# A change to a kernel

A Trainium2 kernel in raw Bass. Each change is traced through the code before it is run; then its result is given, and at the end why.

## The inputs

The reference program's inputs, by name, type and shape:

~~~text
L0_attn_x: float32 [1, 4096, 256]
L0_attn_ln1_g: float32 [256]
L0_attn_ln1_b: float32 [256]
L0_attn_Wqkv: float32 [256, 768]
L0_attn_bqkv: float32 [768]
L0_attn_Wo: float32 [256, 256]
L0_attn_bo: float32 [256]
L0_attn_ln2_g: float32 [256]
L0_attn_ln2_b: float32 [256]
L0_attn_W1: float32 [256, 1024]
L0_attn_b1: float32 [1024]
L0_attn_W2: float32 [1024, 256]
L0_attn_b2: float32 [256]
L0_ffn_rw: float32 [8, 256]
L0_ffn_rb: float32 [8]
L0_ffn_w1: float32 [8, 256, 1024]
L0_ffn_b1: float32 [8, 1024]
L0_ffn_w2: float32 [8, 1024, 256]
L0_ffn_b2: float32 [8, 256]
L0_ffn_sw1: float32 [256, 1024]
L0_ffn_sb1: float32 [1024]
L0_ffn_sw2: float32 [1024, 256]
L0_ffn_sb2: float32 [256]
~~~

## The kernel

This version passes the check below. Parts that the changes do not touch are left out, as marked.

~~~python
import numpy as np
import concourse.bass as bass
from concourse import mybir
from contextlib import ExitStack
F32, BF16, I32 = mybir.dt.float32, mybir.dt.bfloat16, mybir.dt.int32
F32R = mybir.dt.float32r
ACT, ALU, AX = mybir.ActivationFunctionType, mybir.AluOpType, mybir.AxisListType
P = 128
N, D = 4096, 256
H, HD = 16, 16
F, E = 1024, 8
NT = N // P
CH = 512
NC = N // CH
TPC = CH // P
EPS = 1e-5
def root_steps(nc, dve, made, out, var, root, t):
    sem, n = made
    steps = (lambda: nc.vector.reciprocal(out, root),
             lambda: nc.vector.tensor_tensor(t, out, out, ALU.mult),
             lambda: nc.vector.tensor_tensor(t, t, var, ALU.mult),
             lambda: nc.vector.tensor_scalar(t, t, -0.5, 1.5, ALU.mult, ALU.add),
             lambda: nc.vector.tensor_tensor(out, out, t, ALU.mult))
    for step in steps:
        step().then_inc(sem, 1)
        n += 1
        dve.wait_ge(sem, n)
    return n
def product(nc, out, lhs, rhs, pick_l, pick_r, n, ready=None):
    terms = [(b, l, r) for b in range(n) for l, r in ((0, 0), (0, 1), (1, 0))]
    for at, (b, l, r) in enumerate(terms):
        if ready and (l, r) == (0, 0):
            ready(b)
        mm = nc.tensor.matmul(out, pick_l(lhs[l], b), pick_r(rhs[r], b), start=(at == 0), stop=(at == len(terms) - 1))
    return mm
def project_tokens(nc, io, scratch, keep):
    x, wqkv, rwT = io["x"], io["wqkv"], io["rwT"]
    with ExitStack() as ctx:
        sb = lambda name, shape, dt=F32: ctx.enter_context(nc.sbuf_tensor("proj_" + name, shape, dt))
        sem = lambda name: ctx.enter_context(nc.semaphore("proj_" + name))
        X = XN = keep["XN"]
        XNs = sb("XNs", [P, TPC, D])
# ... lines 43 to 49 stand in the diff
        G1 = sb("G1", [P, 2, 2])
        COS = sb("COS", [P, NT, HD])
        SIN = sb("SIN", [P, NT, HD])
        QB = sb("QB", [P, 2, 2 * D])
        QC = sb("QC", [P, 2, 2 * D])
        QS = sb("QS", [P, 2, 2 * D])
        QR = sb("QR", [P, TPC, 2 * D])
        VA = sb("VA", [P, 2, H, 2 * HD])
        S1H, S1L = sb("S1H", [P, 2, F], F32R), sb("S1L", [P, 2, F], F32R)
        S2H, S2L = sb("S2H", [P, F // P, D], F32R), sb("S2L", [P, F // P, D], F32R)
        XTH, XTL = sb("XTH", [P, 2, CH], F32R), sb("XTL", [P, 2, CH], F32R)
        SB1 = sb("SB1", [P, F // P])
# ... lines 62 to 69 stand in the diff
        MV = sb("MV", [P, NT, 2])
        SD = sb("SD", [P, NT])
        VE = sb("VE", [P, NT])
        TN = sb("TN", [P, NT])
        R1 = sb("R1", [P, NT])
        MV2 = sb("MV2", [P, NT, 2])
        SD2 = sb("SD2", [P, NT])
        R2 = sb("R2", [P, NT])
        B2 = sb("B2", [P, NT])
        ident = keep["ident"]
        LG = keep["LG"]
        ps = ctx.enter_context(nc.psum_tensor("psA", [P, 8, CH], F32))
# ... lines 82 to 87 stand in the diff
        h_ps, h_act, y_ps, y_taken, y_out = sem("h_ps"), sem("h_act"), sem("y_ps"), sem("y_taken"), sem("y_out")
        qk_ps, qk_biased, v_ps, v_biased = sem("qk_ps"), sem("qk_biased"), sem("v_ps"), sem("v_biased")
        cosed, sined, rotated = sem("cosed"), sem("sined"), sem("rotated")
        qt_ps, part1, rest1, part2, part3 = sem("qt_ps"), sem("part1"), sem("rest1"), sem("part2"), sem("part3")
        va_ok = sem("va_ok")
        v_out, p_out = [sem("v_out0"), sem("v_out1")], [sem(f"p_out{u}") for u in range(4)]
        consts, first_part = sem("consts"), sem("first_part")
        x_in = [sem(f"x_in{c}") for c in range(NC // 2)]
        xv = x.rearrange("o (t p) d -> p (o t) d", p=P)
        with nc.Block() as block:
            @block.sync
# ... lines 99 to 105 stand in the diff
                                 (BQ[:, :], io["bqkv"].rearrange("(a n) -> a n", a=1).broadcast_to([P, 3 * D])),
                                 (RB[:, :], io["rb"].rearrange("(a n) -> a n", a=1).broadcast_to([P, E])),
                                 (G1[:, 0, :], io["ln1_g"].rearrange("(k p) -> p k", p=P)),
                                 (G1[:, 1, :], io["ln1_b"].rearrange("(k p) -> p k", p=P)),
                                 (SB1[:, :], io["sb1"].rearrange("(f p) -> p f", p=P)),
                                 (SB2[:, :], io["sb2"].rearrange("(a n) -> a n", a=1).broadcast_to([P, D]))):
                    sp.dma_start(dst, src, allow_slow_non_contiguous=True).then_inc(w_in, 16)
                sp.dma_start(QR[:, :, :].rearrange("p a b -> p (a b)").rearrange("p (k f) -> p k f", k=2),
                             io["sw1"].rearrange("(k p) f -> p k f", p=P)).then_inc(s1_in, 16)
                for buf, half in ((QB, 0), (QC, 1)):
                    sp.dma_start(buf[:, :, :].rearrange("p a b -> p (a b)").rearrange("p (f d) -> p f d", d=D),
                                 io["sw2"].rearrange("(h f p) d -> h p f d", p=P, h=2)[half, :, :, :]).then_inc(s2_in, 16)
                with sp.Fori(0, NC) as c:
                    col = sp.snap(c * CH)
                    for j in range(TPC):
                        sp.wait_ge(v_biased, TPC * c + j + 1)
                        sp.dma_start(scratch["v"].rearrange("(t p) n -> p t n", p=P)[:, bass.ds(TPC * c + j, 1), :],
                                     VA[:, j % 2, :, :].rearrange("p h d -> p (h d)").rearrange("p (a n) -> p a n", a=1)).then_inc(v_out[j % 2], 16)
                    for u in range(4):
                        sp.wait_ge(part3, 4 * (c + 1) + u + 1)
                        if u == 0:
                            sp.sem_inc(first_part, 1)
                        sp.dma_start(scratch["qkp"].rearrange("s (u p) n -> u p s n", u=4)[u, :, :, bass.ds(col, CH)],
                                     PT[:, u, :, :]).then_inc(p_out[u], 16)
                    sp.wait_ge(y_taken, 4 * (c + 2))
                    sp.dma_start(scratch["ysh"].rearrange("(t p) d -> p t d", p=P)[:, bass.ds(TPC * c, TPC), :], YS[:, :, :]).then_inc(y_out, 16)
                sp.wait_ge(y_out, 16 * (NC + 1))
                for half in range(2):
                    sp.wait_ge(v_out[half], 16 * (NT // 2 + 1))
                for u in range(4):
                    sp.wait_ge(p_out[u], 16 * (NC + 1))
            @block.gpsimd
            def _(pool):
                nc.gpsimd.memset(ident[:, :], 0.0).then_inc(consts, 1)
                nc.gpsimd.memset(VA[:, :, :, :], 0.0).then_inc(consts, 1)
                pool.wait_ge(consts, 2)
# ... lines 142 to 153 stand in the diff
                        pool.wait_ge(rotated, TPC * c + j + 1)
                        nc.gpsimd.tensor_tensor(
                            QC[:, j % 2, :].rearrange("p (h d) -> p h d", d=HD),
                            QB[:, j % 2, :].rearrange("p (h d) -> p h d", d=HD),
                            COS[:, bass.ds(TPC * c + j, 1), :].broadcast_to([P, 2 * H, HD]), ALU.mult).then_inc(cosed, 1)
            @block.vector
            def _(dve):
                dve.sem_inc(rotated, 2)
                dve.sem_inc(rest1, 2)
                dve.sem_inc(qt_ps, 4)
                dve.sem_inc(part3, 4)
                dve.sem_inc(y_taken, 4)
                dve.sem_inc(y_out, 16)
                dve.sem_inc(v_out[0], 16)
                dve.sem_inc(v_out[1], 16)
                for c in range(NC):
                    dve.wait_ge(x_in[c // 2], 32)
                    for t in range(TPC * c, TPC * (c + 1)):
                        nc.vector.bn_stats(ST[:, t, :], X[:, t, :]).then_inc(stats, 1)
                for t in range(NT):
                    dve.wait_ge(stats, t + 1)
                    nc.vector.bn_aggr(MV[:, t, :], ST[:, t, :]).then_inc(std, 1)
                dve.wait_ge(std, NT)
                nc.vector.tensor_scalar(VE[:, :], MV[:, :, 1], EPS, None, ALU.add).then_inc(std, 1)
                dve.wait_ge(rstd, 1)
                root_steps(nc, dve, (rstd, 1), R1[:, :], VE[:, :], SD[:, :], TN[:, :])
                for t in range(NT):
                    nc.vector.tensor_scalar(XN[:, t, :], X[:, t, :], MV[:, t, 0:1], R1[:, t:t + 1],
                                            ALU.subtract, ALU.mult).then_inc(xn_ready, 1)
                for t in range(NT):
                    dve.wait_ge(xn_ready, t + 1)
                    nc.vector.bn_stats(ST[:, t, :], XN[:, t, :]).then_inc(stats2, 1)
                for t in range(NT):
                    dve.wait_ge(stats2, t + 1)
                    nc.vector.bn_aggr(MV2[:, t, :], ST[:, t, :]).then_inc(std2, 1)
                dve.wait_ge(std2, NT)
                nc.vector.tensor_scalar(VE[:, :], MV2[:, :, 1], EPS, None, ALU.add).then_inc(std2, 1)
# ... lines 191 to 199 stand in the diff
                    nc.vector.tensor_tensor(QR[:, j, :], QC[:, j % 2, :], QS[:, j % 2, :], ALU.add).then_inc(rotated, 1)
                def cut(src, slots, hi, lo, n, count, ready, made_hi, made_lo):
                    for b in range(n + 1):
                        if b < n:
                            if ready is h_act:
                                dve.wait_ge(ready, count + b + 1)
                            nc.vector.tensor_copy(hi[:, b, :], src[:, b % slots, :]).then_inc(made_hi, 1)
# ... lines 207 to 212 stand in the diff
                            dve.wait_ge(xt_ready, 4 * c + 2)
                            cut(XT, 2, XTH, XTL, 2, 2 * c, xt_ready, x_hi, x_lo)
                        dve.wait_ge(qk_ps, TPC * c + j + 1)
                        dve.wait_ge(rotated, TPC * c + j + 1)
                        nc.vector.tensor_tensor(QB[:, j % 2, :], ps[:, QKB + j % 2, :], BQ[:, 0:2 * D], ALU.add).then_inc(qk_biased, 1)
                        dve.wait_ge(v_ps, TPC * c + j + 1)
                        dve.wait_ge(v_out[j % 2], 16 * (2 * c + j // 2 + 1))
                        nc.vector.tensor_tensor(VA[:, j % 2, :, 0:HD],
                                                ps[:, VB + j % 2, 0:D].rearrange("p (h d) -> p h d", d=HD),
                                                BQ[:, 2 * D:3 * D].rearrange("p (h d) -> p h d", d=HD), ALU.add).then_inc(v_biased, 1)
                        nc.vector.tensor_tensor(LG[:, bass.ds(TPC * c + j, 1), :].rearrange("p a e -> p (a e)"),
                                                ps[:, VB + j % 2, D:D + E], RB[:, :], ALU.add).then_inc(keep["routed"], 1)
                        dve.wait_ge(qk_biased, TPC * c + j + 1)
                        qb = QB[:, j % 2, :].rearrange("p (h d) -> p h d", d=HD)
                        qs = QS[:, j % 2, :].rearrange("p (h d) -> p h d", d=HD)
                        for lo, hi in ((0, HD // 2), (HD // 2, 0)):
                            nc.vector.tensor_tensor(qs[:, :, lo:lo + HD // 2], qb[:, :, hi:hi + HD // 2],
                                                    SIN[:, bass.ds(TPC * c + j, 1), lo:lo + HD // 2].broadcast_to([P, 2 * H, HD // 2]),
                                                    ALU.mult).then_inc(sined, 1)
                        if j == 0:
                            dve.wait_ge(qt_ps, 4 * (c + 1))
                        if j > 0:
                            rotate(c, j - 1)
# ... lines 236 to 241 stand in the diff
                                dve.wait_ge(part3, 4 * (c + 1))
                            else:
                                dve.wait_ge(part3, 4 * (c + 1) + u - 1)
                            nc.vector.tensor_tensor(RS[:, u % 2, :], ps[:, QTB + u % 2, :], PT[:, u, 0, :], ALU.subtract).then_inc(rest1, 1)
                        if u > 0:
                            dve.wait_ge(part2, 4 * c + u)
                            nc.vector.tensor_tensor(PT[:, u - 1, 2, :], RS[:, (u - 1) % 2, :], PT[:, u - 1, 1, :],
                                                    ALU.subtract).then_inc(part3, 1)
                        if u > 0:
                            dve.wait_ge(y_ps, TPC * c + u)
                            if u == 1:
                                dve.wait_ge(y_out, 16 * (c + 1))
                            nc.vector.tensor_tensor(YS[:, u - 1, :], ps[:, VB + (u - 1) % 2, 0:D], SB2[:, :], ALU.add).then_inc(y_taken, 1)
            @block.scalar
            def _(act):
                for u in range(4):
# ... lines 258 to 272 stand in the diff
                        nc.scalar.activation(XNN[:, j, :], XN[:, bass.ds(t + j, 1), :].rearrange("p a n -> p (a n)"),
                                             ACT.Identity, scale=R2[:, bass.ds(t + j, 1)], bias=B2[:, bass.ds(t + j, 1)]).then_inc(chunk_in, 1)
                def take(c):
                    for k in range(2):
                        act.wait_ge(xposed, 4 * c + k + 1)
                        nc.scalar.activation(XT[:, k, :], ps[:, TB + k, :], ACT.Copy).then_inc(xt_ready, 1)
                    for k in range(2):
                        act.wait_ge(xposed, 4 * c + k + 3)
                        nc.scalar.activation(NX[:, k, :], ps[:, QKB + k, :], ACT.Identity, scale=G1[:, 0, k:k + 1],
                                             bias=G1[:, 1, k:k + 1]).then_inc(xt_ready, 1)
                stage(0)
                take(0)
                with act.Fori(0, NC) as c:
                    stage((c + 1) % NC * TPC)
                    for f in range(FBK):
                        act.wait_ge(h_ps, FBK * c + f + 1)
                        if f >= 4:
                            act.wait_ge(h_lo, FBK * c + f - 3)
                        nc.scalar.activation(HT[:, f % 4, :], ps[:, TB + f % 4, :], ACT.Gelu, bias=SB1[:, f:f + 1]).then_inc(h_act, 1)
                    take(c + 1)
                    for u in range(5):
                        if u < 4:
                            act.wait_ge(qt_ps, 4 * (c + 1) + u + 1)
                            act.wait_ge(p_out[u], 16 * (c + 1))
                            nc.scalar.activation(PT[:, u, 0, :], ps[:, QTB + u % 2, :], ACT.Copy).then_inc(part1, 1)
                        if u > 0:
                            act.wait_ge(rest1, 4 * c + u + 2)
                            nc.scalar.activation(PT[:, u - 1, 1, :], RS[:, (u - 1) % 2, :], ACT.Copy).then_inc(part2, 1)
            @block.tensor
            def _(pe):
                def transposes(c, hidden):
                    for v, (src, need) in enumerate(((XNs, 1), (XNN, 5))):
                        pe.wait_ge(chunk_in, 5 * c + need)
                        for k in range(2):
                            if hidden is not None:
                                pe.wait_ge(h_act, hidden - 3 + 2 * v + k)
                            for j in range(TPC):
                                mm = nc.tensor.transpose(ps[:, TB + 2 * v + k, j * P:(j + 1) * P], src[:, j, k * P:(k + 1) * P], ident[:, :])
# ... lines 311 to 339 stand in the diff
                        if f >= 4:
                            pe.wait_ge(h_act, FBK * c + f - 3)
                        product(nc, ps[:, TB + f % 4, :], (S1H, S1L), (XTH, XTL), lambda w, k: w[:, k, f * P:(f + 1) * P],
                                lambda x, k: x[:, k, :], 2).then_inc(h_ps, 1)
                    transposes(c + 1, FBK * (c + 1))
                    for j in range(TPC):
                        pe.wait_ge(rest1, 4 * c + j + 1)
                        for i in range(TPC):
                            if j == 0:
                                pe.wait_ge(rotated, TPC * c + i + 3)
                            mm = nc.tensor.transpose(ps[:, QTB + j % 2, i * P:(i + 1) * P], QR[:, i, j * P:(j + 1) * P], ident[:, :])
                        mm.then_inc(qt_ps, 1)
                        if j == 0:
                            pe.wait_ge(keep["routed"], TPC * (c + 2))
                        if j >= 2:
                            pe.wait_ge(y_taken, TPC * (c + 1) + j - 1)
                        product(nc, ps[:, VB + j % 2, 0:D], (HH, HL), (S2H, S2L), lambda h, f: h[:, f, j * P:(j + 1) * P],
                                lambda w, f: w[:, f, :], FBK,
                                (lambda f: pe.wait_ge(h_lo, FBK * c + f + 1)) if j == 0 else None).then_inc(y_ps, 1)
def routing(nc, ctx, scratch, keep, ps):
    CAP = N // E
    sb = lambda name, shape, dt=F32: ctx.enter_context(nc.sbuf_tensor("route_" + name, shape, dt))
    sem = lambda name: ctx.enter_context(nc.semaphore("route_" + name))
    LG, FB, KEPT, SLOT, TAKE = keep["LG"], keep["FB"], keep["KEPT"], keep["SLOT"], keep["TAKE"]
    W8 = sb("W8", [P, E])
    ONE = sb("ONE", [P, NT])
    TOK = sb("TOK", [P, NT])
    TOKI = sb("TOKI", [P, NT], I32)
    tri = sb("tri", [P, P], BF16)
    ones = sb("ones", [P, P], BF16)
    ZR = sb("ZR", [P, D])
    OH = [sb(f"OH{i}", [P, NT, E]) for i in range(2)]
    OHB = sb("OHB", [P, 2, NT, E], BF16)
    A = sb("A", [P, NT, E])
    B = sb("B", [P, NT, E])
    INC = sb("INC", [P, NT, E])
    POS = sb("POS", [P, NT, E])
    M = sb("M", [P, NT])
    R = [sb(f"R{i}", [P, NT]) for i in range(2)]
    PT1 = sb("PT1", [P, NT])
    PT2 = sb("PT2", [P, NT])
    USED = sb("USED", [P, E])
    OVF = sb("OVF", [P, NT])
    T2 = sb("T2", [P, NT])
    S1 = sb("S1", [P, NT])
    S2 = sb("S2", [P, NT])
    consts, cum, link, ohb, slots, sent = sem("r_consts"), sem("r_cum"), sem("r_link"), sem("r_ohb"), sem("r_slots"), sem("r_sent")
    zeroed = sem("r_zeroed")
    over_t = lambda ap: ap.rearrange("p (a e) -> p a e", a=1).broadcast_to([P, NT, E])
    over_e = lambda ap: ap.rearrange("p (t a) -> p t a", a=1).broadcast_to([P, NT, E])
    def zero_places(sp):
        sp.wait_ge(consts, 3)
        for t in range(E * CAP // P):
            sp.dma_start(scratch["xs"][t * P:(t + 1) * P, :], ZR[:, :]).then_inc(zeroed, 16)
    def constants(pool):
        nc.gpsimd.memset(tri[:, :], 1.0).then_inc(consts, 1)
        nc.gpsimd.memset(ones[:, :], 1.0).then_inc(consts, 1)
        nc.gpsimd.memset(ZR[:, :], 0.0).then_inc(consts, 1)
        pool.wait_ge(consts, 3)
        nc.gpsimd.affine_select(out=tri[:, :], in_=tri[:, :], compare_op=ALU.is_gt, fill=0.0, base=0,
                                pattern=[[1, P]], channel_multiplier=-1).then_inc(consts, 1)
        nc.gpsimd.iota(TOKI[:, :], pattern=[[P, NT]], base=0, channel_multiplier=1).then_inc(consts, 1)
    def send_rows(pool):
        pool.wait_ge(slots, 1)
        pool.wait_ge(zeroed, 16 * E * CAP // P)
        for t in range(NT):
            nc.gpsimd.indirect_dma_start(out=scratch["xs"], out_offset=bass.IndirectOffsetOnAxis(ap=SLOT[:, t:t + 1], axis=0),
                                         in_=keep["XN"][:, t, :], in_offset=None).then_inc(sent, 16)
        pool.wait_ge(sent, 16 * NT)
    def count(pe):
        for i in range(2):
            pe.wait_ge(ohb, i + 1)
            pe.wait_ge(consts, 5)
            rhs = OHB[:, i, :, :].rearrange("p t e -> p (t e)")
            nc.tensor.matmul(ps[:, 2 * i, 0:NT * E], tri[:, :], rhs, start=True, stop=True).then_inc(cum, 1)
            nc.tensor.matmul(ps[:, 2 * i + 1, 0:NT * E], ones[:, :], rhs, start=True, stop=True).then_inc(cum, 1)
    def choose(dve):
        v = nc.vector
        made = [0]
        def link_up(ins):
# ... lines 420 to 428 left out
        def places(i, out):
# ... lines 430 to 434 left out
            link_up(v.tensor_tensor(B[:, :, :], INC[:, :, :], B[:, :, :], ALU.subtract))
# ... lines 436 to 456 left out
        link_up(v.tensor_tensor(FB[:, :], OVF[:, :], T2[:, :], ALU.subtract))
# ... lines 458 to 473 left out
HG = 4
NG = H // HG
PAIRS = ((0, 0), (0, 1), (1, 0), (1, 1), (0, 2), (2, 0))
MROW = HD * len(PAIRS)
KROWS = MROW + 2 * HG
# ... lines 479 to 508 left out
def attend(nc, io, scratch, keep):
# ... lines 510 to 529 left out
    with ExitStack() as ctx:
        sb = lambda name, shape, dt=F32: ctx.enter_context(nc.sbuf_tensor("attn_" + name, shape, dt))
        sem = lambda name: ctx.enter_context(nc.semaphore("attn_" + name))
        KS = [sb(f"KS{w}", [P, HG, N], BF16) for w in range(2)]
        V = [sb(f"V{w}", [P, NT, HG * 2 * HD]) for w in range(2)]
        QS = sb("QS", [P, 4, HG, CH], BF16)
# ... lines 536 to 543 left out
        ps = ctx.enter_context(nc.psum_tensor("psB", [P, 8, CH], F32))
        PV, MB = 4, 5
        q_in = [sem(f"q_in{s}") for s in range(4)]
        kv_in = [[sem(f"kv{w}_in{c}") for c in range(NC)] for w in range(2)]
        rows_set, early, consts, masks, kones, stepped = sem("rows_set"), sem("early"), sem("consts"), sem("masks"), sem("kones"), sem("stepped")
        scored, expd, pv_done, ou_ready = sem("scored"), sem("expd"), sem("pv_done"), sem("ou_ready")
        maxed, reduced, negmax, mparts = sem("maxed"), sem("reduced"), sem("negmax"), sem("mparts")
        ou_out = [sem("ou_out0"), sem("ou_out1")]
        zero_places, constants, send_rows, count, choose = routing(nc, ctx, scratch, keep, ps)
        with nc.Block() as block:
            @block.sync
            def _(sp):
                def load_q(group, i):
                    c = steps[i % LS][1]
                    for r, (a, _) in enumerate(PAIRS):
                        sp.dma_start(QS[HD * r:HD * (r + 1), i % 4, :, :],
# ... lines 560 to 645 left out
            def _(pe):
                def max_job(reads, i, off, job, used, q_need):
# ... lines 648 to 657 left out
                    mm = nc.tensor.matmul(ps[:, bank, 0:width], QS[0:MROW, i % 4, h, j * P:(j + 1) * P],
                                          KS[w][0:MROW, h, kc * CH:kc * CH + width], start=True, stop=(kc < c))
                    if kc == c:
                        mm = nc.tensor.matmul(ps[:, bank, width - P:width], idb[:, :], mask_qk[:, :], start=False, stop=True)
                    mm.then_inc(maxed, 1)
                def max_rows(i, s, used, need):
# ... lines 664 to 666 left out
                    for j in range(TPC):
                        mm = nc.tensor.matmul(ps[MROW:KROWS, 2 * (s % 2), j * P:(j + 1) * P],
                                              MH[:, i % 4, j, :, :].rearrange("p s h -> p (s h)"), idb[:, :], start=True, stop=True)
                    mm.then_inc(scored, 1)
                def scores(g, i, k, pair):
# ... lines 672 to 682 left out
                    for b in range(2):
                        h = 2 * pair + b
                        bank = 2 * (s % 2) + b
                        mm = nc.tensor.matmul(ps[:, bank, r * P:CH], KS[w][0:KROWS, h, kb * P:(kb + 1) * P],
                                              QS[0:KROWS, i % 4, h, r * P:CH], start=True, stop=(kb < TPC * c))
                        if kb >= TPC * c:
                            mm = nc.tensor.matmul(ps[:, bank, r * P:(r + 1) * P], idb[:, :], mask_kq[:, :], start=False, stop=True)
                    mm.then_inc(scored, 1)
                def weigh(g, i, k):
# ... lines 692 to 697 left out
                    for h in range(HG):
                        mm = nc.tensor.matmul(ps[32 * h:32 * (h + 1), PV, r * P:CH], V[w][:, kb, 32 * h:32 * (h + 1)],
                                              PB[:, u % RING, h, r * P:CH], start=(k == 0), stop=(k == len(units[i]) - 1))
                    mm.then_inc(pv_done, 1)
# ... lines 702 to 733 left out
            def _(act):
                def rows(i, s, need):
                    act.wait_ge(scored, need)
                    for pair in range(2):
                        nc.scalar.activation(QS[MROW:KROWS, i % 4, 2 * pair:2 * pair + 2, :],
                                             ps[MROW:KROWS, 2 * (s % 2):2 * (s % 2) + 1, :].broadcast_to([2 * HG, 2, CH]),
                                             ACT.Copy).then_inc((rows_set, expd)[pair], 1)
                def sums(g, i):
                    act.wait_ge(pv_done, RING + g * U_PER + u_base[i + 1])
                    act.wait_ge(ou_out[i % 2], 32 * HG * (g * (LS // 2) + i // 2 + 1))
                    nc.scalar.activation(OU[:, i % 2, :], ps[:, PV, :], ACT.Copy).then_inc(ou_ready, 1)
# ... lines 745 to 766 left out
            def _(dve):
# ... lines 768 to 772 left out
                def finish(m, all_jobs, before):
# ... lines 774 to 782 left out
                    nc.vector.tensor_tensor(MH[:, slot, :, 1, :], nm, MH[:, slot, :, 0, :], ALU.subtract).then_inc(mparts, 1)
# ... lines 784 to 795 left out
def networks(nc, io, scratch, keep, kind):
# ... lines 797 to 800 left out
    with ExitStack() as ctx:
        sb = lambda name, shape, dt=F32: ctx.enter_context(nc.sbuf_tensor(f"{name}_{kind}", shape, dt))
        sem = lambda name: ctx.enter_context(nc.semaphore(f"{kind}_{name}"))
        EB = E if experts else 1
        XI = sb("XI", [P, TPC, D])
# ... lines 806 to 814 left out
        ps = ctx.enter_context(nc.psum_tensor(f"ps_{kind}", [P, 8, CH], F32))
        TB, YB, OB = 0, 4, 6
        b_in, x_in, w2_hi, w2_lo = sem("b_in"), sem("x_in"), sem("w2_hi"), sem("w2_lo")
        xposed, x_sb, x_hi, x_lo = sem("xposed"), sem("x_sb"), sem("x_hi"), sem("x_lo")
        h_ps, h_act, h_hi, h_lo = sem("h_ps"), sem("h_act"), sem("h_hi"), sem("h_lo")
        y_ps, y_taken, y_done, y_out = sem("y_ps"), sem("y_taken"), sem("y_done"), sem("y_out")
        stepped = sem("stepped")
        if experts:
            w1_in, w1_hi, w1_lo, w2_in = sem("w1_in"), sem("w1_hi"), sem("w1_lo"), sem("w2_in")
            AO, DN, AT = sb("AO", [P, 2, CH]), sb("DN", [P, 2, CH]), sb("AT", [P, 2, CH])
            RC = sb("RC", [P, CH])
            WO, BO = sb("WO", [P, 2, D]), sb("BO", [P, D])
            ST = sb("ST", [P, NT, 6])
            wo_in, den_in, inv, inv_out, ao_in = sem("wo_in"), sem("den_in"), sem("inv"), sem("inv_out"), sem("ao_in")
            at_ready, o_ps, o_sum, x1_ready, st_ready, mv_ready = sem("at"), sem("o_ps"), sem("o_sum"), sem("x1"), sem("st"), sem("mv")
        if dense:
# ... lines 831 to 833 left out
            YS, YG = sb("YS", [P, TPC, D]), sb("YG", [P, TPC, D])
            G = sb("G", [P, TPC, D])
            TI = sb("TI", [P, TPC], I32)
            xi_ready, y_sum = sem("xi"), sem("y_sum")
            index, indexed, root, product_made, ys_in, yg_in, kept, mixed, gated = sem("index"), sem("indexed"), sem("root"), sem("product"), sem("ys_in"), sem("yg_in"), sem("kept"), sem("mixed"), sem("gated")
        nb = 2 if experts else 4
        row = lambda ap, n: ap.rearrange("(a n) -> a n", a=1).broadcast_to([P, n])
        tile = lambda buf, i, j: buf[:, bass.ds(TPC * i + j, 1), :].rearrange("p a d -> p (a d)")
        quarter = lambda w, q: w[:, :, :].rearrange("p a b -> p (a b)")[:, q * KX * F // QW:(q + 1) * KX * F // QW]
        with nc.Block() as block:
            @block.sync
            def _(sp):
# ... lines 846 to 874 left out
                with sp.Fori(0, NC) as i:
# ... lines 876 to 890 left out
                    if dense:
                        sp.wait_ge(gated, i + 1)
                        sp.sem_inc(stepped, 1)
                        sp.dma_start(YS[:, :, :], scratch["ysh"].rearrange("(t p) d -> p t d", p=P)[:, bass.ds(i * TPC, TPC), :]).then_inc(ys_in, 16)
# ... lines 895 to 910 left out
            def _(pool):
                def low(raw, hi, lo, q, ready, done, need):
                    pool.wait_ge(ready, need)
                    nc.gpsimd.tensor_tensor(quarter(lo, q), quarter(raw, q), quarter(hi, q).bitcast(F32), ALU.subtract).then_inc(done, 1)
# ... lines 915 to 943 left out
            def _(pe):
                def transposes():
                    for k in range(KX):
                        for j in range(TPC):
                            mm = nc.tensor.transpose(ps[:, TB + k, j * P:(j + 1) * P], XI[:, j, k * P:(k + 1) * P], ident[:, :])
                        mm.then_inc(xposed, 1)
                pe.wait_ge(*((x_in, 16) if experts else (xi_ready, TPC)))
                transposes()
                with pe.Fori(0, NC) as i:
# ... lines 953 to 955 left out
                    for f in range(FBK):
                        pe.wait_ge(h_act, FBK * i + f + 1)
                        product(nc, ps[:, f % 4, :], (W1H, W1L), (XH, XL), lambda w, k: w[:, k, f * P:(f + 1) * P],
# ... lines 959 to 962 left out
                    if experts:
                        pe.wait_ge(at_ready, 2 * (i + 2))
                        for j in range(TPC):
# ... lines 966 to 968 left out
                            for k in range(2):
                                mm = nc.tensor.matmul(ps[:, OB + j % 2, 0:D], AT[:, k, j * P:(j + 1) * P], WO[:, k, :], start=(k == 0), stop=(k == 1))
                            mm.then_inc(o_ps, 1)
                    pe.wait_ge(w2_lo, QW * (i + 1) if experts else QW)
                    for j in range(TPC):
                        pe.wait_ge(y_taken, TPC * i + j + 1)
                        product(nc, ps[:, YB + j % 2, 0:D], (HH, HL), (W2H, W2L), lambda h, f: h[:, f, j * P:(j + 1) * P],
# ... lines 976 to 978 left out
            def _(act):
                act.sem_inc(h_act, 4)
                def high(raw, hi, q, done):
                    nc.scalar.activation(quarter(hi, q), quarter(raw, q), ACT.Copy).then_inc(done, 1)
                def evacuate(need):
                    for k in range(KX):
# ... lines 985 to 987 left out
                        else:
                            nc.scalar.activation(XF[:, k, :], ps[:, TB + k, :], ACT.Copy).then_inc(x_sb, 1)
# ... lines 990 to 1002 left out
                with act.Fori(0, NC) as i:
# ... lines 1004 to 1016 left out
                    if dense:
                        act.wait_ge(mixed, TPC * (i + 1))
                        act.wait_ge(y_done, TPC * (i + 1))
                        nc.scalar.activation(G[:, :, :], YS[:, :, :], ACT.Silu).then_inc(gated, 1)
            @block.vector
            def _(dve):
# ... lines 1023 to 1027 left out
                def center(i):
                    for j in range(TPC):
                        nc.vector.tensor_scalar(XI[:, j, :], tile(X1, i, j), tile(MV, i, j)[:, 0:1], RD[:, bass.ds(TPC * i + j, 1)],
                                                ALU.subtract, ALU.mult).then_inc(xi_ready, 1)
                def cut(src, hi, lo, n, count, ready, made_hi, made_lo):
                    for b in range(n + 1):
                        if b < n:
                            dve.wait_ge(ready, count + b + 1 + (4 if ready is h_act else 0))
                            nc.vector.tensor_copy(hi[:, b, :], src[:, b, :]).then_inc(made_hi, 1)
                        if b > 0:
                            dve.wait_ge(made_hi, count + b)
                            nc.vector.tensor_tensor(lo[:, b - 1, :], src[:, b - 1, :], hi[:, b - 1, :].bitcast(F32), ALU.subtract).then_inc(made_lo, 1)
# ... lines 1040 to 1044 left out
                cut(XF, XH, XL, KX, 0, x_sb, x_hi, x_lo)
# ... lines 1046 to 1049 left out
                with dve.Fori(0, NC) as i:
# ... lines 1051 to 1058 left out
                    cut(HT, HH, HL, FBK, FBK * i, h_act, h_hi, h_lo)
                    if dense:
# ... lines 1061 to 1065 left out
                        for j in range(TPC):
                            at = bass.ds(TPC * i + j, 1)
                            dve.wait_ge(kept, TPC * i + j + 1)
                            nc.vector.scalar_tensor_tensor(YS[:, j, :], YS[:, j, :], keep["FB"][:, at], YG[:, j, :], ALU.mult, ALU.add).then_inc(mixed, 1)
# ... lines 1070 to 1080 left out
                    cut(XF, XH, XL, KX, KX * (i + 1), x_sb, x_hi, x_lo)
# ... lines 1082 to 1109 left out
        sb = lambda name, shape, dt=F32: ctx.enter_context(nc.sbuf_tensor(name, shape, dt))
# ... lines 1111 to 1123 left out
_INS = {"x": "L0_attn_x", "ln1_g": "L0_attn_ln1_g", "ln1_b": "L0_attn_ln1_b", "wqkv": "L0_attn_Wqkv", "bqkv": "L0_attn_bqkv",
# ... lines 1125 to 1132 left out
def kernel(**inputs):
# ... lines 1134 to 1142 left out
    for short, a in arrays.items():
        feed[f"in_{short}"] = a
        io[short] = nc.dram_tensor(f"in_{short}", a.shape, mybir.dt.from_np(a.dtype), kind="ExternalInput").ap()
    io["out"] = nc.dram_tensor("out", (1, N, D), F32, kind="ExternalOutput").ap()
# ... lines 1147 to 1149 left out
~~~

## The check

Each version is built for the chip and then run in the instruction-level simulator with its race detector on. The run must end, and the outputs must be finite and agree with the reference within bounds. A version can fail by a data race, a semaphore race, a deadlock, NaN or inf, wrong values, a read of memory that it has not written, or a refusal by the build. The simulator fills memory that was never written with NaN and refuses most reads of bytes that still belong to an earlier tile.

## Change 1, to the kernel above

~~~diff
--- before.py
+++ after.py
@@ -43,7 +43,8 @@
         XNN = sb("XNN", [P, TPC, D])
         XT = sb("XT", [P, 2, CH])
         NX = sb("NX", [P, 2, CH])
-        W = sb("W", [P, 2, 3 * D])
+        NXH, NXL = sb("NXH", [P, 2, CH], F32R), sb("NXL", [P, 2, CH], F32R)
+        WH, WL = sb("WH", [P, 2, 3 * D], F32R), sb("WL", [P, 2, 3 * D], F32R)
         RW = sb("RW", [P, 2, E])
         BQ = sb("BQ", [P, 3 * D])
         RB = sb("RB", [P, E])
@@ -62,8 +63,13 @@
         SB2 = sb("SB2", [P, D])
         HT = sb("HT", [P, 4, CH])
         HH, HL = sb("HH", [P, F // P, CH], F32R), sb("HL", [P, F // P, CH], F32R)
-        RAW = [QR[:, q, :] for q in range(4)] + [buf[:, q, :] for buf in (QB, QC) for q in range(2)]
         YS = sb("YS", [P, TPC, D])
+        flat = lambda w: w[:, :, :].rearrange("p a b -> p (a b)")
+        pieces = lambda w, n, size=CH: [w[:, q * size:(q + 1) * size] for q in range(n)]
+        WRAW = [flat(buf)[:, 0:3 * D] for buf in (QS, YS)]
+        RAW = pieces(WRAW[0], 2, 3 * D // 2) + pieces(WRAW[1], 2, 3 * D // 2) + pieces(flat(QR), 4) + pieces(flat(QB), 2) + pieces(flat(QC), 2)
+        HIGH = pieces(flat(WH), 4, 3 * D // 2) + pieces(flat(S1H), 4) + pieces(flat(S2H), 4)
+        LOW = pieces(flat(WL), 4, 3 * D // 2) + pieces(flat(S1L), 4) + pieces(flat(S2L), 4)
         PT = sb("PT", [P, 4, 3, CH], BF16)
         RS = sb("RS", [P, 2, CH])
         ST = sb("ST", [P, NT, 6])
@@ -82,6 +88,7 @@
         TB, QKB, VB, QTB = 0, 2, 4, 6
         FBK = F // P
         s1_in, s2_in, s_hi, s_lo, x_hi, x_lo, h_hi, h_lo = [sem(n) for n in ("s1_in", "s2_in", "s_hi", "s_lo", "x_hi", "x_lo", "h_hi", "h_lo")]
+        nx_hi, nx_lo = sem("nx_hi"), sem("nx_lo")
         w_in, stats, std, rstd = sem("w_in"), sem("stats"), sem("std"), sem("rstd")
         xn_ready, stats2, std2, rstd2 = sem("xn_ready"), sem("stats2"), sem("std2"), sem("rstd2")
         chunk_in, xposed, xt_ready = sem("chunk_in"), sem("xposed"), sem("xt_ready")
@@ -99,7 +106,8 @@
             def _(sp):
                 for c in range(NC):
                     sp.dma_start(X[:, TPC * c:TPC * (c + 1), :], xv[:, TPC * c:TPC * (c + 1), :]).then_inc(x_in[c // 2], 16)
-                for dst, src in ((W[:, :, :], wqkv.rearrange("(k p) n -> p k n", p=P)),
+                for dst, src in ((WRAW[0], wqkv[0:P, :]),
+                                 (WRAW[1], wqkv[P:2 * P, :]),
                                  (RW[:, :, :], rwT.rearrange("(k p) n -> p k n", p=P)),
                                  (COS[:, :, :], io["cos"].rearrange("(t p) d -> p t d", p=P)),
                                  (SIN[:, :, :], io["sin"].rearrange("(t p) d -> p t d", p=P)),
@@ -142,12 +150,10 @@
                 nc.gpsimd.affine_select(out=ident[:, :], in_=ident[:, :], compare_op=ALU.not_equal, fill=1.0,
                                         base=0, pattern=[[-1, P]], channel_multiplier=1).then_inc(va_ok, 1)
                 nc.gpsimd.memset(VA[:, :, :, HD:HD + 1], 1.0).then_inc(va_ok, 1)
-                for q in range(8):
-                    flat = lambda w: w[:, :, :].rearrange("p a b -> p (a b)")[:, q % 4 * CH:(q % 4 + 1) * CH]
+                for q in range(len(RAW)):
                     pool.wait_ge(s_hi, q + 1)
-                    nc.gpsimd.tensor_tensor(flat((S1L, S2L)[q // 4]), RAW[q],
-                                            flat((S1H, S2H)[q // 4]).bitcast(F32), ALU.subtract).then_inc(s_lo, 1)
-                pool.wait_ge(w_in, 16 * 10)
+                    nc.gpsimd.tensor_tensor(LOW[q], RAW[q], HIGH[q].bitcast(F32), ALU.subtract).then_inc(s_lo, 1)
+                pool.wait_ge(w_in, 16 * 11)
                 with pool.Fori(0, NC) as c:
                     for j in range(TPC):
                         pool.wait_ge(qk_biased, TPC * c + j + 1)
@@ -191,9 +197,9 @@
                 dve.wait_ge(rstd2, 1)
                 root_steps(nc, dve, (rstd2, 1), R2[:, :], VE[:, :], SD2[:, :], TN[:, :])
                 nc.vector.scalar_tensor_tensor(B2[:, :], MV2[:, :, 0], -1.0, R2[:, :], ALU.mult, ALU.mult).then_inc(rstd2, 1)
-                dve.wait_ge(w_in, 16 * 10)
+                dve.wait_ge(w_in, 16 * 11)
                 dve.wait_ge(va_ok, 2)
-                dve.wait_ge(s_lo, 8)
+                dve.wait_ge(s_lo, len(RAW))
                 def rotate(c, j):
                     dve.wait_ge(cosed, TPC * c + j + 1)
                     dve.wait_ge(sined, 2 * (TPC * c + j + 1))
@@ -207,6 +213,8 @@
                         if b > 0:
                             dve.wait_ge(made_hi, count + b)
                             nc.vector.tensor_tensor(lo[:, b - 1, :], src[:, (b - 1) % slots, :], hi[:, b - 1, :].bitcast(F32), ALU.subtract).then_inc(made_lo, 1)
+                dve.wait_ge(xt_ready, 4)
+                cut(NX, 2, NXH, NXL, 2, 0, xt_ready, nx_hi, nx_lo)
                 with dve.Fori(0, NC) as c:
                     for j in range(TPC):
                         if j == 2:
@@ -236,6 +244,9 @@
                     rotate(c, TPC - 1)
                     cut(HT, 4, HH, HL, FBK, FBK * c, h_act, h_hi, h_lo)
                     for u in range(5):
+                        if u == 2:
+                            dve.wait_ge(xt_ready, 4 * c + 8)
+                            cut(NX, 2, NXH, NXL, 2, 2 * (c + 1), xt_ready, nx_hi, nx_lo)
                         if u < 4:
                             dve.wait_ge(part1, 4 * c + u + 1)
                             if u < 2:
@@ -258,15 +269,14 @@
                     act.sem_inc(p_out[u], 16)
                 act.wait_ge(std, NT + 1)
                 nc.scalar.activation(SD[:, :], VE[:, :], ACT.Sqrt).then_inc(rstd, 1)
-                for q in range(8):
-                    flat = lambda w: w[:, :, :].rearrange("p a b -> p (a b)")[:, q % 4 * CH:(q % 4 + 1) * CH]
-                    if q % 4 == 0:
-                        act.wait_ge((s1_in, s2_in)[q // 4], 16 * (1 + q // 4))
-                    nc.scalar.activation(flat((S1H, S2H)[q // 4]), RAW[q], ACT.Copy).then_inc(s_hi, 1)
+                for q in range(len(RAW)):
+                    if q in (0, 4, 8):
+                        act.wait_ge(*{0: (w_in, 16 * 11), 4: (s1_in, 16), 8: (s2_in, 32)}[q])
+                    nc.scalar.activation(HIGH[q], RAW[q], ACT.Copy).then_inc(s_hi, 1)
                 act.wait_ge(std2, NT + 1)
                 nc.scalar.activation(SD2[:, :], VE[:, :], ACT.Sqrt).then_inc(rstd2, 1)
                 act.wait_ge(rstd2, 7)
-                act.wait_ge(w_in, 16 * 10)
+                act.wait_ge(w_in, 16 * 11)
                 def stage(t):
                     nc.scalar.activation(XNs[:, :, :], XN[:, bass.ds(t, TPC), :], ACT.Copy).then_inc(chunk_in, 1)
                     for j in range(TPC):
@@ -311,29 +321,29 @@
                             mm.then_inc(xposed, 1)
                 pe.sem_inc(keep["routed"], TPC)
                 pe.wait_ge(va_ok, 1)
-                pe.wait_ge(w_in, 16 * 10)
+                pe.wait_ge(w_in, 16 * 11)
                 transposes(0, None)
+                pe.wait_ge(s_lo, len(RAW))
                 with pe.Fori(0, NC) as c:
                     pe.wait_ge(xt_ready, 4 * c + 4)
+                    pe.wait_ge(nx_lo, 2 * (c + 1))
                     for j in range(TPC):
                         tok = slice(j * P, (j + 1) * P)
                         if j >= 2:
                             pe.wait_ge(qk_biased, TPC * c + j - 1)
-                        for k in range(2):
-                            mm = nc.tensor.matmul(ps[:, QKB + j % 2, :], NX[:, k, tok], W[:, k, 0:2 * D], start=(k == 0), stop=(k == 1))
-                        mm.then_inc(qk_ps, 1)
+                        product(nc, ps[:, QKB + j % 2, :], (NXH, NXL), (WH, WL), lambda x, k: x[:, k, tok],
+                                lambda w, k: w[:, k, 0:2 * D], 2).then_inc(qk_ps, 1)
                         if j == 0:
                             pe.wait_ge(y_taken, TPC * (c + 1))
                         if j >= 2:
                             pe.wait_ge(keep["routed"], TPC * (c + 1) + j - 1)
-                        for k in range(2):
-                            nc.tensor.matmul(ps[:, VB + j % 2, 0:D], NX[:, k, tok], W[:, k, 2 * D:3 * D], start=(k == 0), stop=(k == 1))
+                        product(nc, ps[:, VB + j % 2, 0:D], (NXH, NXL), (WH, WL), lambda x, k: x[:, k, tok],
+                                lambda w, k: w[:, k, 2 * D:3 * D], 2)
                         for k in range(2):
                             mm = nc.tensor.matmul(ps[:, VB + j % 2, D:D + E], XT[:, k, tok], RW[:, k, :], start=(k == 0), stop=(k == 1))
                         mm.then_inc(v_ps, 1)
                     for f in range(FBK):
                         if f == 0:
-                            pe.wait_ge(s_lo, 8)
                             pe.wait_ge(x_lo, 2 * (c + 1))
                         if f == 2:
                             pe.wait_ge(qk_biased, TPC * (c + 1))
~~~

### Trace

1. The diff, hunk by hunk.
 - Hunk 1: `W` goes. `NXH, NXL` [P,2,512] F32R and `WH, WL` [P,2,768] F32R arrive.
 - Hunk 2: `WRAW` aliases the first 768 columns of `QS` and `YS`. `RAW`, `HIGH` and `LOW` become 12-entry lists.
 - Hunk 3: semaphores `nx_hi`, `nx_lo`.
 - Hunk 4: the `wqkv` load becomes two DMAs on `w_in`.
 - Hunk 5: the Pool low-part loop runs 12 trips. `w_in` target 176.
 - Hunk 6: DVE waits `w_in` 176 and `s_lo` 12.
 - Hunk 7: a `cut` of `NX` before the DVE loop.
 - Hunk 8: a `cut` of `NX` at `u == 2`.
 - Hunk 9: the ACT high-part loop, 12 trips with waits at 0, 4 and 8.
 - Hunk 10: PE waits `s_lo` 12 before its loop and `nx_lo` inside it; the QK matmuls (banks 2, 3) and V matmuls (banks 4, 5) become `product` calls.

2. Space. Growth is 8192 B for `NXH, NXL` and 12288 - 6144 B for the weights, 14336 B in all. The proj total per partition is formed in parts.
 - XNs, XNN, XT, NX: 16384. NXH/NXL: 8192. WH/WL: 12288. Subtotal 36864.
 - RW 64, BQ 3072, RB 32, G1 16, COS and SIN 4096. Subtotal 44144.
 - QB, QC, QS 12288, QR 8192, VA 4096. Subtotal 68720.
 - S1 and S2 pairs 32768, XTH/XTL 8192, SB1 and SB2 1056. Subtotal 110736.
 - HT 8192, HH/HL 32768, YS 4096, PT 12288, RS 4096. Subtotal 172176.
 - ST to B2: 768 + 256 + 512 + 256 + 384 = 2176. Total 174352.

 The visible `keep` tensors add XN 32768, ident 512 and LG 1024, plus FB, KEPT, SLOT and TAKE, taken as [P,NT] of 4-byte elements from their indexing, 512. That gives 209168 B. The Trainium skill's SBUF page gives about 208 KiB usable on trn2, 212992 B, so 3824 B remain. The allocation of `keep` is left out, so further entries or padding cannot be excluded. A second 32 KiB token buffer in `keep` is excluded: the old total, 194832 B, would already have overflowed with it. The sum fits on what is printed, with a small margin.

3. Names and shapes. `flat` and `pieces` are defined after `QS`, `QR`, `QB`, `QC` and `YS`, as the order of the `sb` lines shows. `flat(QS)` has 1024 columns and so has `flat(YS)` (4 x 256); both admit `[:, 0:768]`. `RAW` has 2 + 2 + 4 + 2 + 2 = 12 pieces. `HIGH` has 4 of 384 (1536 = 2 x 768), 4 of 512 (S1H, 2048) and 4 of 512 (S2H, 2048). Pieces 0 and 1 pair `wqkv[0:128]` with `WH[:, 0]`; pieces 2 and 3 pair `wqkv[128:256]` with `WH[:, 1]`. Piece 8 is QB's first half with the first 512 columns of S2H, as the `sw2` DMA fills it. The mapping is right, and no printed line of `project_tokens` still names `W`.

4. The `w_in` count. The tuple list is now WRAW0, WRAW1, RW, COS, SIN, BQ, RB, G1 twice, SB1, SB2: 11 DMAs, 176. Pool, DVE, ACT (twice) and PE all wait `16 * 11`. The DMA page warns that several DMAs on one semaphore make intermediate values meaningless; only the full total is waited for here, so each wait means all have landed.

5. ACT high loop. At q=0 it waits `w_in` 176, at q=4 `s1_in` 16, at q=8 `s2_in` 32 (two DMAs of 16). Each piece's bytes are loaded before it is read. Could this block DVE? DVE needs `rstd` 1, and that Sqrt stands before the loop; `rstd2` follows the loop, which depends only on DMAs. No cycle.

6. Pool low loop. `pool.wait_ge(s_hi, q + 1)` runs 1 to 12, and `s_hi` is incremented only by ACT, in order. The subtraction takes SBUF operands only, so Pool is legal for it. For q=0 the raw data's DMA is ordered through `w_in`, then ACT, then `s_hi`. No Pool instruction of this loop reads or writes anything that another one of the loop writes, so the skew between the Q7 cores does not matter among them.

7. Reuse of `QS` and `YS`. DVE's first write of `qs` and its first write of `YS` both come after `dve.wait_ge(s_lo, len(RAW))`, 12. The twelfth increment follows all Pool reads and, through `s_hi`, all ACT reads. SP reads `YS` only after `y_taken` 4(c+2), so with the seed of 4 it follows four DVE writes. The staging bytes are free in time.

8. Weights on PE. `pe.wait_ge(s_lo, len(RAW))` stands before the Fori, after `transposes(0, None)`. Both halves of W and of S1 and S2 are therefore complete, which covers the removed `s_lo` wait at f=0. Nothing writes them later. The Pool loop needs nothing from PE, so the wait ends.

9. DVE prologue cut. `take(0)` raises `xt_ready` to 4 after both NX evacuations. DVE waits 4, copies NX block 0, copies block 1, waits `nx_hi` 1, makes lo 0, waits `nx_hi` 2, makes lo 1. `nx_lo` ends at 2. `take(0)` needs `xposed` from PE's first transposes, which need `chunk_in`, and ACT's `stage(0)` needs `rstd2` 7: 1 from ACT, 5 from `root_steps`, 1 from B2, all issued by DVE earlier. No cycle. PE at c=0 waits `nx_lo` 2: met.

10. The cut in the loop. At c, u=2, DVE waits `xt_ready` 4c+8; `take(c+1)` brings it to 4(c+2) = 4c+8. Could DVE's wait hold up something `take(c+1)` needs? ACT issues `take(c+1)` before its first `part1`, and DVE already waited `part1` 4c+1 at u=0, so the new wait is met on arrival. With count 2(c+1), the `nx_hi` waits are 2c+3 and 2c+4, matching 2 from the prologue plus 2 per trip. At c=3 they are 9 and 10, and `nx_lo` becomes 10, as PE at c=4 requires. At c=7 the cut takes the wrapped chunk and ends at 18; PE's last wait was 16.

11. Overwriting `NXH`/`NXL` at u=2 of trip c. PE's readers are the products of the same trip, j=0 to 3. DVE waited `v_ps` 4c+4 at j=3, and that increment sits on a matmul after both products. The Trainium skill's tensor page says MATMULs start and complete in program order, so all those reads are finished.

12. Overwriting `NX` in `take(c+1)`. The reader is now DVE's cut for chunk c, ending with `nx_lo` 2(c+1). ACT does not wait on `nx_lo`. It does wait `xposed` 4(c+1)+3, incremented by transposes PE issues after `pe.wait_ge(nx_lo, 2 * (c + 1))`. At c=0: `nx_lo` 2, then PE, then `xposed` 7, then the ACT write of NX. Ordered. `XT` is still read directly by PE and by the old cut, whose `x_lo` wait stays.

13. PSUM. The QK product writes 512 columns of bank 2 or 3, one bank exactly; for j>=2 it waits `qk_biased` 4c+j-1. ACT has left banks 2 and 3 by `xt_ready` 4c+4. The V product opens one group in columns 0:256 and ends it before the RW matmul's start flag in 256:264. That flag clears bits, not data, by the PSUM page, and V adds nothing afterwards.

14. Operands and values. `NXH`, `NXL`, `WH` and `WL` are written as F32R by the same instruction kinds that make XTH, XTL, S1H and S1L. The lambdas give a [128,128] slice against 512 or 256 columns. Six matmuls sum hi·hi, hi·lo and lo·hi for k=0 and 1; only lo·lo is dropped. The routing logits keep the F32 XT and RW matmul, so expert choice is not touched.

15. Weighing. No fault was met. The riskiest new access is ACT's overwrite of `NX` while DVE may still be cutting it; `pe.wait_ge(nx_lo, 2 * (c + 1))` ahead of `transposes(c + 1, ...)` closes it. What remains open is the 3824 B of room against the unprinted `keep` and, less so, precision. The forecast is a pass.

Verdict before the run: it passes the check (chance of passing: 84 in 100).

### Result

The version passed the check.

## Why change 1 passed

A near version was refused by the build:

~~~text
AssertionError: ran out of SBUF while allocating tensor proj_RS (dt.float32[128, 2, 512]); need 4096B, have 3520B (base=225824, top=229344)
  line 1155, in kernel: build(nc, io)
  line 1124, in build: project_tokens(nc, io, scratch, keep)
  line 73, in project_tokens: RS = sb("RS", [P, 2, CH])
  line 39, in <lambda>: sb = lambda name, shape, dt=F32: ctx.enter_context(nc.sbuf_tensor("proj_" + name, shape, dt))
~~~

From that version to this one (the hunks that bear on the fault; 4 others are left out):

~~~diff
--- before.py
+++ after.py
@@ -45,5 +45,4 @@
         NX = sb("NX", [P, 2, CH])
         NXH, NXL = sb("NXH", [P, 2, CH], F32R), sb("NXL", [P, 2, CH], F32R)
-        W = sb("W", [P, 2, 3 * D])
         WH, WL = sb("WH", [P, 2, 3 * D], F32R), sb("WL", [P, 2, 3 * D], F32R)
         RW = sb("RW", [P, 2, E])
@@ -65,9 +64,11 @@
         HT = sb("HT", [P, 4, CH])
         HH, HL = sb("HH", [P, F // P, CH], F32R), sb("HL", [P, F // P, CH], F32R)
-        pieces = lambda w, n: [w[:, :, :].rearrange("p a b -> p (a b)")[:, q * CH:(q + 1) * CH] for q in range(n)]
-        RAW = pieces(W, 3) + pieces(QR, 4) + pieces(QB, 2) + pieces(QC, 2)
-        HIGH = pieces(WH, 3) + pieces(S1H, 4) + pieces(S2H, 4)
-        LOW = pieces(WL, 3) + pieces(S1L, 4) + pieces(S2L, 4)
         YS = sb("YS", [P, TPC, D])
+        flat = lambda w: w[:, :, :].rearrange("p a b -> p (a b)")
+        pieces = lambda w, n, size=CH: [w[:, q * size:(q + 1) * size] for q in range(n)]
+        WRAW = [flat(buf)[:, 0:3 * D] for buf in (QS, YS)]
+        RAW = pieces(WRAW[0], 2, 3 * D // 2) + pieces(WRAW[1], 2, 3 * D // 2) + pieces(flat(QR), 4) + pieces(flat(QB), 2) + pieces(flat(QC), 2)
+        HIGH = pieces(flat(WH), 4, 3 * D // 2) + pieces(flat(S1H), 4) + pieces(flat(S2H), 4)
+        LOW = pieces(flat(WL), 4, 3 * D // 2) + pieces(flat(S1L), 4) + pieces(flat(S2L), 4)
         PT = sb("PT", [P, 4, 3, CH], BF16)
         RS = sb("RS", [P, 2, CH])
@@ -106,5 +107,6 @@
                 for c in range(NC):
                     sp.dma_start(X[:, TPC * c:TPC * (c + 1), :], xv[:, TPC * c:TPC * (c + 1), :]).then_inc(x_in[c // 2], 16)
-                for dst, src in ((W[:, :, :], wqkv.rearrange("(k p) n -> p k n", p=P)),
+                for dst, src in ((WRAW[0], wqkv[0:P, :]),
+                                 (WRAW[1], wqkv[P:2 * P, :]),
                                  (RW[:, :, :], rwT.rearrange("(k p) n -> p k n", p=P)),
                                  (COS[:, :, :], io["cos"].rearrange("(t p) d -> p t d", p=P)),
~~~

The place most likely to break was SBUF space. The split weights `WH, WL` take 12288 B per partition and `NXH, NXL` 8192 B, against 6144 B given back by dropping `W`: a growth of 14336 B.

The line that holds it is `WRAW = [flat(buf)[:, 0:3 * D] for buf in (QS, YS)]`, which stages the raw weights in buffers already owned. Each takes 768 of 1024 columns.

The near version kept `W = sb("W", [P, 2, 3 * D])` as staging. Its message gives base 225824 at `proj_RS`, 3520 B left, 4096 B needed. Without the 6144 B of `W` the base is 219680; `RS` and the 2176 B from `ST` to `B2` end near 225952, about 3392 B under the top of 229344.

The loan is safe in time because DVE's first writes of `QS` and `YS` follow `dve.wait_ge(s_lo, len(RAW))`, after ACT's and Pool's last reads of the raw data, and the two loads are covered by `act.wait_ge` on `w_in` at `16 * 11`.

The deciding rule, from the message, is that each tensor must fit below the top.

On a chip. No chip run of this version is shown, and a pass in the simulator leaves that open.

The trace in hindsight. The forecast was right. Step 2 decided it on space, and steps 4 to 7 closed the borrowed staging.

Step 2's "3824 B remain" is wrong: the message implies about 3392 B. The sum of the proj tensors, 174352 B, recounts exactly. Of the gap of 432 B, 32 B is a top 32 B below 224 KiB; the rest is not printed and may lie in the left-out `keep` allocation, which the step partly guessed, or in padding. The base without `W`, 219680, also sits 16784 B above the trace's count up to `RS`, 202896, which fits the 16 KiB scratch of the SBUF page plus about 400 B, so page and message agree closely.

The pass settles the open doubts on `keep` and on precision within the check's bounds.

To carry over. When a change adds split copies of weights beside large buffers, add up SBUF in bytes through the last tensor. Where the raw data borrows another buffer, find the wait that puts the owner's first write after the last raw read.
